# A change to a kernel

A Trainium2 kernel in raw Bass. Each change is traced through the code before it is run; then its result is given, and at the end why.

## The inputs

The reference program's inputs, by name, type and shape:

~~~text
x: float32 [3125, 256]
src: int32 [100000]
dst: int32 [100000]
edge_weight: float32 [100000]
L0_gnn_wq: float32 [256, 256]
L0_gnn_bq: float32 [256]
L0_gnn_wk: float32 [256, 256]
L0_gnn_bk: float32 [256]
L0_gnn_wv: float32 [256, 256]
L0_gnn_bv: float32 [256]
L0_gnn_ws: float32 [256, 256]
L0_gnn_bs: float32 [256]
L0_gnn_we: float32 [1, 1]
L0_gnn_be: float32 [1]
L0_gnn_g1: float32 [256]
L0_gnn_b1: float32 [256]
L0_gnn_g2: float32 [256]
L0_gnn_b2: float32 [256]
L0_gnn_w_ff1: float32 [256, 512]
L0_gnn_b_ff1: float32 [512]
L0_gnn_w_ff2: float32 [512, 256]
L0_gnn_b_ff2: float32 [256]
L0_ffn_router_w: float32 [32, 256]
L0_ffn_router_b: float32 [32]
L0_ffn_W1: float32 [32, 256, 64]
L0_ffn_b1: float32 [32, 64]
L0_ffn_W2: float32 [32, 64, 256]
L0_ffn_b2: float32 [32, 256]
~~~

## The kernel

This version passes the check below. Parts that the changes do not touch are left out, as marked.

~~~python
import concourse.bass as bass
from concourse import mybir
from contextlib import ExitStack
F32 = mybir.dt.float32
F32R = mybir.dt.float32r
BF16 = mybir.dt.bfloat16
I32 = mybir.dt.int32
U32 = mybir.dt.uint32
ALU = mybir.AluOpType
ACT = mybir.ActivationFunctionType
AX = mybir.AxisListType.X
N, D, E = 3125, 256, 100000
FF = 2 * D
NEXP, HID = 32, 64
EPS = 1e-5
RSQRT = float(0x5F3759DF)
NEWTON = 3
P = 128
TILE = 125
NT = N // TILE
KH = D // P
CHUNK = 128
SUB = 2
PC = 8
PP = 98
EROW = PC * CHUNK
NC = PP * PC
SPAN = SUB * CHUNK
PS = PC // SUB
NS = PP * PS
WIN = 5
NW = N // WIN
STEPS = -(-E // SPAN) + NW - 1
GROUP = 2
GC = GROUP * SUB
LOADG = 8
BODY = 2 * LOADG
NG = -(-STEPS // (BODY * GROUP)) * BODY
TURNS = NG // BODY
SLOTS = NG * GROUP
SBLK = SLOTS // P
LO = 128
ROW = NT * LO
DIST = 5
TABW = 2 * CHUNK + 3 * CHUNK // 2
BIG = 1e30
MAGIC = 12582912.0
SHIFT = 30.0
SCALE = float(D) ** -0.5
MT = (N + NEXP * (P - 1)) // P
ZROWS = MT * P // (2 * TURNS)
XROW = HID + 1
W_ROW = KH * HID + D + 1
SCH = [(c, min(512, ROW - c)) for c in range(0, ROW, 512)]
TRG = [(g, min(4, NT - g)) for g in range(0, NT, 4)]
class Order:
    def __init__(self, eng, sem, per=None):
        self.eng, self.sem, self.per, self.base, self.n = eng, sem, per, 0, 0
    def begin(self, t):
        self.base, self.n = t * self.per, 0
    def end(self):
        assert self.n == self.per, (self.n, self.per)
    def __call__(self, ins, mark=None):
        ins.then_inc(self.sem, 1)
        self.n += 1
        self.eng.wait_ge(self.sem, self.base + self.n)
        if mark is not None:
            self.eng.sem_inc(mark, 1)
def gnn_moe(nc, x, src, dst, edge_weight, wq, bq, wk, bk, wv, bv, ws, bs, we, be, g1, b1, g2, b2,
            w_ff1, b_ff1, w_ff2, b_ff2, router_w, router_b, W1, eb1, W2, eb2, out):
    ctx = ExitStack()
    with ctx:
        def sb(name, shape, dt=F32):
            return ctx.enter_context(nc.sbuf_tensor(name, shape, dt))
        def sem(name):
            return ctx.enter_context(nc.semaphore(name))
        def sem2(name):
            return [sem(name + "0"), sem(name + "1")]
        edge_tab = nc.dram_tensor("edge_tab", [NC, TABW], F32)
        term_rows = nc.dram_tensor("term_rows", [3, SLOTS * SUB, CHUNK], BF16)
        dist_dram = nc.dram_tensor("dist_dram", [DIST, LO], BF16)
        last_lin = nc.dram_tensor("last_lin", [NW], U32)
        adj = nc.dram_tensor("adj", [SLOTS * WIN, ROW], F32)
        xs_dram = nc.dram_tensor("xs_dram", [MT * P, D], F32)
        ys_dram = nc.dram_tensor("ys_dram", [MT * P, D], F32)
        w_dram = nc.dram_tensor("w_dram", [NEXP * P, W_ROW], F32)
        q_dram = nc.dram_tensor("q_dram", [NT, P, KH * TILE], F32)
# ... lines 88 to 95 left out
        before = sb("before", [P, P])
# ... lines 97 to 114 left out
        with nc.sbuf_tensor("kT", [P, KH, NT, LO], F32) as kT, nc.sbuf_tensor("tables", [P, KH * ROW], F32) as tables:
# ... lines 116 to 120 left out
        V = V_buf[0:TILE, :].rearrange("p (t d) -> p t d", d=D)
        x1 = sb("x1", [TILE, NT, D])
        ARENA = 19050
        arena = sb("arena", [P, ARENA])
        at = [0]
        def view(cols, rows_=P):
            at[0] += cols
            assert at[0] <= ARENA, at[0]
            return arena[0:rows_, at[0] - cols:at[0]]
        step_space = at[0]
        w_e, neg_e = view(EROW, PP), view(EROW + 1, PP)
        F_e, B_e, t_e, dstf = (view(EROW, PP) for _ in range(4))
        di, si = view(EROW, PP).bitcast(I32), view(EROW, PP).bitcast(I32)
        srcf, hi_e, sq_e, sqh_e = F_e, neg_e, w_e, B_e
        edges_only = at[0]
        tab_e = view(PC * TABW, PP).rearrange("p (k c) -> p k c", k=PC)
        codes_o, vals_o = tab_e[:, :, 0:CHUNK], tab_e[:, :, CHUNK:2 * CHUNK]
        terms_o = tab_e[:, :, 2 * CHUNK:TABW].bitcast(BF16).rearrange("p k (c e) -> p k c e", c=3)
        edges_end = at[0]
        gath = arena[:, 0:SBLK * SUB * TABW].rearrange("p (b u c) -> p b u c", b=SBLK, u=SUB)
        assert SBLK * SUB * TABW <= edges_only
        cmp_o = view(4 * P)
        s_row, o_row, iota_c = view(4 * P), view(4 * P), view(4 * P)
        cmp_s, s_row, o_row, iota_c = (v[:, 0:NS] for v in (cmp_o, s_row, o_row, iota_c))
        diag_flat = view(SBLK * P)
        diag = diag_flat.rearrange("p (b e) -> p b e", b=SBLK)
        s_diag = diag_flat[0:PP, 0:NS]
        e_diag = diag_flat[0:PP, NS:NS + 4 * PP]
        diag_c, diag_e = s_diag.rearrange("p (b e) -> p b e", b=PS), e_diag.rearrange("p (b e) -> p b e", b=4)
        c_row = view(SLOTS)
        code_tab, nval_tab = (tables[:, i * SLOTS * SUB:(i + 1) * SLOTS * SUB] for i in range(2))
        keep_tab = tables[:, 2 * SLOTS * SUB:2 * SLOTS * SUB + SLOTS]
        h = view(2 * D, TILE).rearrange("p (s d) -> p s d", s=2)
        hT, qs = (view(2 * KH * TILE).rearrange("p (s k t) -> p s k t", s=2, k=KH) for _ in range(2))
        at[0] = step_space
        STAGES = 4
        Xs = view(STAGES * GC * TILE).rearrange("p (s k m) -> p s k m", s=STAGES, k=GC)
        Ys = view(STAGES * GC * LO).rearrange("p (s k l) -> p s k l", s=STAGES, k=GC)
        stage = view(STAGES * GROUP * LO).rearrange("p (s k l) -> p s k l", s=STAGES, k=GROUP)
        assert at[0] <= SBLK * SUB * TABW
        at[0] = SBLK * SUB * TABW
        LOADW = LOADG * GC * CHUNK
        dist_rows = view(LOADW)[0:DIST, :].bitcast(BF16).rearrange("p (s c) -> p s c", s=2)
        assert at[0] <= edges_end
        at[0] = 0
        A_sb = view(2 * ROW).rearrange("p (s c) -> p s c", s=2)
        Z = view(2 * ROW).rearrange("p (s c) -> p s c", s=2)
        PT = view(2 * NT * TILE).rearrange("p (s j d) -> p s j d", s=2, j=NT)
        at[0] = 0
        def two(*shape):
            n = 2
            for d in shape:
                n *= d
            v = view(n)
            if len(shape) == 1:
                return v.rearrange("p (s c) -> p s c", s=2)
            return v.rearrange("p (s a c) -> p s a c", s=2, a=shape[0])
        gT, x1T, xfT = two(FF // P, TILE), two(KH, TILE), two(KH, TILE)
        x1c, xf = two(D), two(D)
        x_all = view(NT * D, TILE).rearrange("p (t d) -> p t d", d=D)
        xf_all = x_all
        owner = view(MT * NEXP).rearrange("p (j e) -> p j e", e=NEXP)
        RT = NT * NEXP
        k_flat = kT[:, :, :, :].rearrange("p k j l -> p (k j l)")
        lg, work, hot, total, upto, fresh = (k_flat[:, i * RT:(i + 1) * RT] for i in range(6))
        by_tile = lambda ap: ap.rearrange("p (t e) -> p t e", e=NEXP)
        by_exp = lambda ap: ap.rearrange("p (e t) -> p e t", t=NT)
        ES = 8
        xs, ws_e = (V_buf[:, a:a + ES * n].rearrange("p (s c) -> p s c", s=ES) for a, n in ((0, D), (ES * D, W_ROW + 1)))
        xsT, hid, ys = (view(ES * n).rearrange("p (s c) -> p s c", s=ES) for n in (KH * P, P, D))
        best, exp_of, pos = (view(NT, TILE) for _ in range(3))
        pos_i, own_row, oidx = view(NT, TILE).bitcast(U32), view(MT).bitcast(U32), view(ES).bitcast(U32)
        ntile, tincl, tbase, own = view(NEXP), view(NEXP), view(NEXP), view(MT)
        w1s, w2s = ws_e[:, :, 0:KH * HID], ws_e[:, :, KH * HID:W_ROW]
        fcol = sb("fcol", [P, PS])
        guards = sb("guards", [P, 2])
        cnt = sb("cnt", [P, SBLK])
        cidx = sb("cidx", [P, SUB, SBLK], U32)
# ... lines 199 to 205 left out
        qT = wq_sb[:, :, :].rearrange("p k n -> p (k n)")[:, 0:2 * KH * TILE].rearrange("p (s k t) -> p s k t", s=2, k=KH)
        st0 = tables[0:TILE, KH * ROW - 6 * NT:KH * ROW].rearrange("p (t c) -> p t c", c=6)
        assert 2 * SLOTS * SUB + SLOTS + 7 * NT <= KH * ROW
        st1 = wv_sb[0:TILE, 0, 0:6 * NT].rearrange("p (t c) -> p t c", c=6)
        small_at = [0]
        def small(cols):
            small_at[0] += cols
            return wk_sb[0:TILE, 0, small_at[0] - cols:small_at[0]]
# ... lines 214 to 218 left out
        var, dif = sb("var", [TILE, NT]), sb("dif", [TILE, NT])
        nmr = tables[0:TILE, KH * ROW - 7 * NT:KH * ROW - 6 * NT]
        mx, mxr, nmax, den, rden = (small(n) for n in (8, 1, 2, 2, 2))
        has = small(2)
        yt = ws_sb[0:TILE, 0, :]
        bank = [ctx.enter_context(nc.psum_tensor(f"bank{i}", [P, 512], F32)) for i in range(8)]
        XLOADS = 5
# ... lines 226 to 232 left out
        terms_stored = sem("terms_stored")
        code_set, idx_set, rel_set, tabT_done, tab_set, keep_set = (sem(n) for n in (
            "code_set", "idx_set", "rel_set", "tabT_done", "tab_set", "keep_set"))
        gath_in = [sem(f"gath_in{b}") for b in range(SBLK)]
        last_set, last_stored, last_in, arow_set = (sem(n) for n in ("last_set", "last_stored", "last_in", "arow_set"))
# ... lines 238 to 240 left out
        h_ready, hT_ps, hT_ready, kq_ps, vs_ps, k_ready, q_ready, vs_ready = (sem(n) for n in (
            "h_ready", "hT_ps", "hT_ready", "kq_ps", "vs_ps", "k_ready", "q_ready", "vs_ready"))
        q_stored = sem2("q_stored")
# ... lines 244 to 246 left out
        stored = [sem(f"stored{q}") for q in range(STAGES)]
# ... lines 248 to 265 left out
        NWB = NW // TILE
        NCONST = 8
# ... lines 268 to 273 left out
        def node_tile(v, t):
            return v[:, bass.ds(t, 1), :].rearrange("p t d -> p (t d)")
        R_LAG = 7
        KV_FIRST = 5
        def skewed(eng, front, back, pause=None):
            def pair(i):
                front(2 * i + 1, 1, i)
                back(2 * i, 0, i)
                front(2 * i + 2, 0, i + 1)
                back(2 * i + 1, 1, i)
# ... lines 284 to 292 left out
            back(NT - 1, 0, NT // 2)
        def pipeline(eng, *stages, n=NT, per=2):
            most = max(lag for _, lag in stages)
            begin = -(-(most + per + 1) // per)
            end = n // per
            def at_time(i, r):
                for step, lag in stages:
                    c = r - lag
                    if not (isinstance(i, int) and not 0 <= per * i + c < n):
                        step(per * i + c, c % per, i + c // per)
            for t in range(per * begin):
                at_time(t // per, t % per)
            with eng.Fori(begin, end) as i:
                for r in range(per):
                    at_time(i, r)
            for t in range(per * end, n + most):
                at_time(t // per, t % per)
        def staged(norm_, front, back):
            def step(t, s, u, v):
                if not (isinstance(t, int) and t + 1 >= NT):
                    front(t + 1, 1 - s, v)
                if not (isinstance(t, int) and t + 2 >= NT):
                    norm_(t + 2, s, u + 1)
                back(t, s, u)
# ... lines 317 to 322 left out
        def each(eng, step):
            for t in range(3):
                step(t, t % 2, t // 2)
            with eng.Fori(1, NT // 2) as i:
                step(2 * i + 1, 1, i)
                step(2 * i + 2, 0, i + 1)
        def turns(eng, step):
            def turn(i):
                for j in range(BODY):
                    step(i * BODY + j, j, i)
            turn(0)
            with eng.Fori(1, TURNS - 1) as i:
                turn(i)
            turn(TURNS - 1)
        def wait_from(eng, s, value):
            if not (isinstance(value, int) and value <= 0):
                eng.wait_ge(s, value)
        def product_bank(j):
            return bank[j % 2 + 4 * (j % STAGES // 2)]
        def j_bank(first, s):
            return first + s % 2
# ... lines 344 to 364 left out
        def _(sp):
# ... lines 366 to 386 left out
            for b in range(WIN):
                sp.dma_start(arow0[b:TILE:WIN, :], spread, allow_slow_non_contiguous=True).then_inc(last_in, 16)
            sp.wait_ge(code_set, 1)
            sp.wait_ge(val_set, 1)
# ... lines 391 to 397 left out
            def load_rows(n, s):
                sp.dma_start(dist_rows[2:DIST, s, :], term_rows.ap().rearrange("c i e -> c (i e)")[
                    :, bass.ds(n * LOADW, LOADW)]).then_inc(rows_in[s], 16)
# ... lines 401 to 404 left out
            def put(g, j, i):
                if j % LOADG == 0:
                    sp.dma_start(xs_dram.ap()[bass.ds((2 * i + j // LOADG) * ZROWS, ZROWS), :], zeros[0:ZROWS, 0:D]).then_inc(xs_zeroed, 16)
                if j % LOADG == LOADG - 2 and not (isinstance(i, int) and i == TURNS - 1):
                    sp.wait_ge(dist_done, g + 2)
                    load_rows(2 * i + j // LOADG + 2, j // LOADG)
                sp.wait_ge(sums_ready, g + 1)
                sp.dma_start(adj_v[:, bass.ds(g * GROUP, GROUP), :],
                             stage[0:TILE, j % STAGES, :, :]).then_inc(stored[j % STAGES], 16)
            turns(sp, put)
            def load_q(t, s, u):
                wait_from(sp, q_split, t - 1)
                sp.dma_start(qT[:, s, :, :].rearrange("p k t -> p (k t)"),
                             q_v[:, bass.ds(t, 1), :].rearrange("p t c -> p (t c)")).then_inc(q_in[s], 16)
                if isinstance(t, int):
                    for dst_ap, src_ap in w_parts[2 * t:2 * t + 2]:
                        sp.dma_start(dst_ap, src_ap, allow_slow_non_contiguous=True).then_inc(w_made, 16)
            sp.wait_ge(q_stored[0], 16 * (NT // 2 + 1))
            sp.wait_ge(q_stored[1], 16 * (NT // 2))
            each(sp, load_q)
            sp.wait_ge(x1_ready, NT)
# ... lines 426 to 429 left out
            def load_xs(j, s, u):
                wait_from(sp, xsT_ps, j - ES + 1)
                sp.dma_start(xs[:, s, :], node_tile(xs_v, j)).then_inc(xs_in[s], 16)
            def put_ys(j, s, u):
                sp.wait_ge(ys_set, j + 1)
                sp.dma_start(node_tile(ys_v, j), ys[:, s, :]).then_inc(ys_stored[s], 16)
            pipeline(sp, (load_xs, 0), (put_ys, 6), n=MT, per=ES)
            for i in range(XLOADS):
                c = slice(i * NT // XLOADS, (i + 1) * NT // XLOADS)
# ... lines 439 to 442 left out
        def _(pool):
# ... lines 444 to 446 left out
            pool.wait_ge(pool_ord, 2)
            nc.gpsimd.affine_select(out=ident[:, :], in_=ident[:, :], compare_op=ALU.not_equal, fill=1.0, base=0,
                                    pattern=[[-1, P]], channel_multiplier=1).then_inc(consts_set, 1)
            nc.gpsimd.memset(ones[:, :], 1.0).then_inc(consts_set, 1)
            nc.gpsimd.iota(iota_c[:, :], [[1, PS], [PS, PP]], base=0, channel_multiplier=0,
                           allow_small_or_imprecise_dtypes=True).then_inc(consts_set, 1)
            nc.gpsimd.iota(iota_row[:, :], [[1, P]], base=0, channel_multiplier=0,
                           allow_small_or_imprecise_dtypes=True).then_inc(consts_set, 1)
            nc.gpsimd.iota(step_col[:, :], [[P, SBLK]], base=0, channel_multiplier=1,
                           allow_small_or_imprecise_dtypes=True).then_inc(consts_set, 1)
            nc.gpsimd.iota(win_col[:, :], [[TILE, NWB]], base=0, channel_multiplier=1,
                           allow_small_or_imprecise_dtypes=True).then_inc(consts_set, 1)
            nc.gpsimd.memset(kT[:, :, :, TILE:LO], 0.0).then_inc(consts_set, 1)
            nc.gpsimd.memset(minus_half[:, :], -0.5).then_inc(consts_set, 1)
            pool.wait_ge(kv_params_in, 16 * len(first_params))
            pool.wait_ge(consts_set, NCONST)
            for k in range(KH):
                d = ws_sb[:, k, k * P:(k + 1) * P]
                nc.gpsimd.tensor_tensor(d, d, ident[:, :], ALU.add).then_inc(ws_set, 1)
            nc.gpsimd.affine_select(out=before[:, :], in_=before[:, :], compare_op=ALU.is_gt, fill=0.0, base=0,
                                    pattern=[[1, P]], channel_multiplier=-1).then_inc(ws_set, 1)
            pool.wait_ge(idx_set, 1)
            pool.wait_ge(tab_stored, 16)
            for b in range(SBLK):
                for u in range(SUB):
                    nc.gpsimd.indirect_dma_start(
                        gath[:, b, u, :], None, edge_tab.ap()[:, :],
                        bass.IndirectOffsetOnAxis(ap=cidx[:, u, b:b + 1], axis=0)).then_inc(gath_in[b], 16)
            nc.gpsimd.memset(dist_rows[0:2, :, :], 1.0).then_inc(ones_set, 1)
            pool.wait_ge(arow_set, 1)
            for q in range(STAGES):
                pool.wait_ge(stored[q], 16 * (NG // STAGES))
            def fetch(t, s, u):
                wait_from(pool, p_ready, t - 1)
                nc.gpsimd.tensor_copy(gidx[0:TILE, s:s + 1], arow[0:TILE, bass.ds(t, 1)]).then_inc(gidx_set, 1)
                pool.wait_ge(gidx_set, t + 1)
                pool.sem_inc(pool_mark, 1)
                nc.gpsimd.indirect_dma_start(
                    A_sb[0:TILE, s, :], None, adj.ap()[:, :],
                    bass.IndirectOffsetOnAxis(ap=gidx[0:TILE, s:s + 1], axis=0)).then_inc(a_in[s], 16)
            each(pool, fetch)
            def ffn_offset(t, s, u):
                pool.wait_ge(x1c_set, t + 1)
                pool.sem_inc(pool_mark, 1)
                nc.gpsimd.tensor_tensor(node_tile(x1, t), node_tile(x1, t), row["bf2"][0:TILE, :], ALU.add).then_inc(x1b_set, 1)
            def norm_offset(t, s, u):
                if isinstance(t, int) and t == 0:
                    for i in range(XLOADS):
                        pool.wait_ge(nodes_in[i], 32)
                nc.gpsimd.tensor_tensor(node_tile(x_all, t), node_tile(x_all, t), row["b2"][0:TILE, :], ALU.add).then_inc(xb_set, 1)
            def inverse_spread(rs, mv, s, done, t):
                nc.gpsimd.tensor_scalar_add(rs[:, s:s + 1], mv[:, s, 1:2], EPS).then_inc(done, 1)
                pool.wait_ge(done, 2 * t + 1)
                pool.sem_inc(pool_mark, 1)
                nc.gpsimd.tensor_tensor(rs[:, s:s + 1], rs[:, s:s + 1], minus_half[:, :], ALU.pow).then_inc(done, 1)
            def spread_2(t, s, u):
                pool.wait_ge(mv2_set, t + 1)
                pool.sem_inc(pool_mark, 1)
                inverse_spread(rs2, mv2, s, rs2_set, t)
            def spread_3(t, s, u):
                pool.wait_ge(mv3_set, t + 1)
                pool.sem_inc(pool_mark, 1)
                inverse_spread(rs3, mv3, s, rs3_set, t)
            pool.wait_ge(params_in, 16 * len(params))
            pipeline(pool, (spread_3, 6), (ffn_offset, 0), (spread_2, 4), (norm_offset, 4))
            pool.wait_ge(xs_zeroed, 16 * 2 * TURNS)
            pool.wait_ge(pos_set, 1)
            for t in range(NT):
                nc.gpsimd.indirect_dma_start(xs_dram.ap()[:, :], bass.IndirectOffsetOnAxis(ap=pos_i[:, t:t + 1], axis=0),
                                             xf_all[:, t, :], None).then_inc(xs_stored, 16)
            pool.wait_ge(w_made, 16 * len(w_parts))
            pool.wait_ge(own_set, 1)
            def weights(j, s, u):
                wait_from(pool, o_ps, j - ES + 1)
                nc.gpsimd.tensor_copy(oidx[:, s:s + 1], own_row[:, bass.ds(j, 1)]).then_inc(oidx_set, 1)
                pool.wait_ge(oidx_set, j + 1)
                pool.sem_inc(pool_mark, 1)
                nc.gpsimd.indirect_dma_start(ws_e[:, s, 0:W_ROW], None, w_dram.ap()[:, :],
                                             bass.IndirectOffsetOnAxis(ap=oidx[:, s:s + 1], axis=0)).then_inc(w_in[s], 16)
            pipeline(pool, (weights, 0), n=MT, per=ES)
            for s in range(ES):
                pool.wait_ge(ys_stored[s], 16 * (MT // ES))
            for i in range(XLOADS):
                for t in range(i * NT // XLOADS, (i + 1) * NT // XLOADS):
                    nc.gpsimd.indirect_dma_start(xf_all[:, t, :], None, ys_dram.ap()[:, :],
                                                 bass.IndirectOffsetOnAxis(ap=pos_i[:, t:t + 1], axis=0)).then_inc(gath_in[i], 16)
        @block.scalar
        def _(act):
# ... lines 535 to 544 left out
            def n_norm(t, s, u):
                wait_from(act, hT_ps, t - 1)
                nc.scalar.activation(h[:, s, :], node_tile(V, t), ACT.Identity, bias=nmr[:, bass.ds(t, 1)],
                                     scale=rstd[:, bass.ds(t, 1)]).then_inc(h_ready, 1)
            def n_front(t, s, u):
                act.wait_ge(hT_ps, t + 1)
                wait_from(act, vs_ps, t - 1)
                nc.scalar.copy(hT[:, s, :, :], bank[2 + s][:, 0:KH * TILE].rearrange("p (k t) -> p k t", k=KH)).then_inc(hT_ready, 1)
            def n_back(t, s, u):
# ... lines 554 to 558 left out
                if isinstance(t, int):
                    act.wait_ge(q_ready, 1)
                wait_from(act, q_stored[s], 16 * u)
                for m in range(KH):
                    ins = nc.scalar.activation(qs[:, s, m, :], bank[4 + s][:, (KH + m) * TILE:(KH + m + 1) * TILE], ACT.Identity,
# ... lines 564 to 569 left out
                act.dma_start(q_v[:, bass.ds(t, 1), :].rearrange("p t c -> p (t c)"),
                              qs[:, s, :, :].rearrange("p k t -> p (k t)")).then_inc(q_stored[s], 16)
            step = staged(n_norm, n_front, n_back)
            def turn_of_nodes(i):
                step(2 * i, 0, i, i)
                step(2 * i + 1, 1, i, i + 1)
# ... lines 576 to 587 left out
                def steps(tab):
                    return tab[:, b * SUB * P:(b + 1) * SUB * P].rearrange("p (i u) -> p i u", u=SUB)
# ... lines 590 to 592 left out
            def columns(g, j, i):
                s, q = j % 2, j % STAGES
                act.wait_ge(dist_done, g + 1)
                wait_from(act, prod_done, g - STAGES + 1)
                for k in range(GC):
                    i = g * GC + k
                    ins = nc.scalar.activation(Ys[:, q, k, :], bank[2 + s][:, k * LO:(k + 1) * LO], ACT.Relu,
                                               scale=nval_tab[:, bass.ds(i, 1)])
                ins.then_inc(y_ready, 1)
            turns(act, columns)
            def exps(t, s, b):
                c, n = SCH[b]
                ins = nc.scalar.activation(Z[0:TILE, s, c:c + n], Z[0:TILE, s, c:c + n], ACT.Exp, bias=nmax[:, s:s + 1])
                if b == len(SCH) - 1:
                    ins.then_inc(e_ready, 1)
            def key_parts(b):
                c, n = SCH[b]
                j = slice(c // LO, (c + n) // LO)
                nc.scalar.copy(k_hi[:, :, j, :], kT[:, :, j, :]).then_inc(k_hi_set, 1)
            def query_parts(t, s, u):
                act.wait_ge(q_in[s], 16 * (u + 1))
                wait_from(act, s_ready, len(SCH) * (t - 1))
                nc.scalar.copy(q_hi[:, s, :, :], qT[:, s, :, :]).then_inc(q_hi_set, 1)
# ... lines 616 to 631 left out
            act.wait_ge(k_ready, NT)
            act.wait_ge(sums_ready, NG)
            for b in range(len(SCH)):
                key_parts(b)
# ... lines 636 to 647 left out
            def f_pick(t, s, u):
                act.wait_ge(x1n_set, t + 1)
                wait_from(act, x1T_ps, t - 1)
                nc.scalar.copy(x1c[0:TILE, s, :], node_tile(x1, t)).then_inc(x1c_set, 1)
            def f_copy(t, s, u):
                act.wait_ge(x1T_ps, t + 1)
                wait_from(act, f1_ps, t - 1)
                nc.scalar.copy(x1T[:, s, :, :], bank[s][:, 0:KH * TILE].rearrange("p (k t) -> p k t", k=KH)).then_inc(x1T_set, 1)
            def f_gelu(t, s, u):
                act.wait_ge(f1_ps, t + 1)
                wait_from(act, f2_ps, t - 1)
                for m in range(FF // P):
                    ins = nc.scalar.activation(gT[:, s, m, :], bank[2 + s][:, m * TILE:(m + 1) * TILE], ACT.Gelu_apprx_tanh,
                                               bias=bf1_col[:, m:m + 1])
                ins.then_inc(g_set, 1)
            def r_pick(t, s, u):
                act.wait_ge(xf_set, t + 1)
                wait_from(act, xfT_ps, t - 1)
                nc.scalar.copy(xf[0:TILE, s, :], node_tile(xf_all, t)).then_inc(xfc_set, 1)
            def r_copy(t, s, u):
                act.wait_ge(xfT_ps, t + 1)
                wait_from(act, lg_ps, t - 1)
                nc.scalar.copy(xfT[:, s, :, :], bank[6 + s][:, 0:KH * TILE].rearrange("p (k t) -> p k t", k=KH)).then_inc(xfT_set, 1)
            pipeline(act, (f_pick, 0), (r_copy, R_LAG + 1), (f_gelu, 1), (f_copy, 0), (r_pick, R_LAG))
            act.wait_ge(ones_row, 1)
            def e_copy(j, s, u):
                act.wait_ge(xsT_ps, j + 1)
                wait_from(act, hid_ps, j - ES + 1)
                nc.scalar.copy(xsT[:, s, :], bank[j_bank(0, s)][:, 0:KH * P]).then_inc(xsT_set, 1)
            def e_relu(j, s, u):
                act.wait_ge(hid_ps, j + 1)
                wait_from(act, o_ps, j - ES + 1)
                nc.scalar.activation(hid[0:HID, s, :], bank[j_bank(2, s)][0:HID, 0:P], ACT.Relu,
                                     bias=w2s[0:HID, s, D:D + 1]).then_inc(hid_set, 1)
            pipeline(act, (e_relu, 2), (e_copy, 0), n=MT, per=ES)
        @block.vector
        def _(dve):
            V_ = nc.vector
# ... lines 686 to 690 left out
            def rounded(ap, in_ap, mul, add):
                od(V_.tensor_scalar(ap, in_ap, mul, add, ALU.mult, ALU.add))
                od(V_.tensor_scalar_add(ap, ap, MAGIC))
                od(V_.tensor_scalar_add(ap, ap, -MAGIC))
            def statistics(st, t0=0, t1=NT):
                st = st[:, t0:t1, :]
                mean_, dif_, var_, rstd_ = (v[:, t0:t1] for v in (mean, dif, var, rstd))
                od(V_.tensor_tensor(mean_, st[:, :, 1], st[:, :, 4], ALU.add))
                od(V_.tensor_scalar_mul(mean_, mean_, 0.5))
                od(V_.tensor_tensor(dif_, st[:, :, 1], st[:, :, 4], ALU.subtract))
                od(V_.tensor_tensor(var_, st[:, :, 2], st[:, :, 5], ALU.add))
                od(V_.scalar_tensor_tensor(dif_, dif_, 0.25, dif_, ALU.mult, ALU.mult))
                od(V_.tensor_scalar(var_, var_, 1.0 / D, EPS, ALU.mult, ALU.add))
                od(V_.tensor_tensor(var_, var_, dif_, ALU.add))
                od(V_.tensor_single_scalar(rstd_.bitcast(I32), var_.bitcast(I32), 1, ALU.logical_shift_right))
                od(V_.tensor_scalar(rstd_.bitcast(I32), rstd_.bitcast(I32), -1.0, RSQRT, ALU.mult, ALU.add))
                for _ in range(NEWTON):
                    od(V_.tensor_tensor(dif_, rstd_, rstd_, ALU.mult))
                    od(V_.tensor_tensor(dif_, dif_, var_, ALU.mult))
                    od(V_.tensor_scalar(dif_, dif_, -0.5, 1.5, ALU.mult, ALU.add))
                    od(V_.tensor_tensor(rstd_, rstd_, dif_, ALU.mult))
            def st_tile(st, t):
                return st[:, bass.ds(t, 1), :].rearrange("p t c -> p (t c)")
            def normalised(out_ap, in_ap, t):
                return V_.tensor_scalar(out_ap, in_ap, mean[:, bass.ds(t, 1)], rstd[:, bass.ds(t, 1)],
                                        ALU.subtract, ALU.mult)
# ... lines 717 to 805 left out
            od(V_.scalar_tensor_tensor(pmod[:, :], pmod[:, :], -float(WIN), step_col[:, 0:1], ALU.mult, ALU.add))
            dve.wait_ge(last_in, 16 * WIN)
            od(V_.tensor_copy(arowf[0:TILE, :], arow0[0:TILE, :]))
            od(V_.tensor_scalar_add(arowf[0:TILE, :], arowf[0:TILE, :], pmod[0:TILE, 0:1]))
# ... lines 810 to 815 left out
            V_.tensor_tensor(keep_tab[:, 1:SLOTS], c_row[:, 1:SLOTS], c_row[:, 0:SLOTS - 1],
                             ALU.subtract).then_inc(keep_set, 1)
            dve.wait_ge(keep_set, 1)
            dve.wait_ge(tab_set, SBLK)
            dve.wait_ge(terms_stored, 16 * SUB * SBLK)
            def one_hot(g, s, k):
                cols = slice(k * SUB, (k + 1) * SUB)
                ins = V_.tensor_tensor(Xs[:, s, cols, :], iota_row[:, 0:TILE].unsqueeze(1).to_broadcast([P, SUB, TILE]),
                                       code_tab[:, bass.ds(g * GC + k * SUB, SUB)].unsqueeze(2).to_broadcast([P, SUB, TILE]),
                                       ALU.is_equal)
                if k == GROUP - 1:
                    ins.then_inc(x_ready, 1)
# ... lines 828 to 830 left out
            def sums(g, j, i):
                q = j % STAGES
                dve.wait_ge(prod_done, g + 1)
                wait_from(dve, stored[q], 16 * ((BODY // STAGES) * i + j // STAGES))
                for k in range(GROUP):
                    first = isinstance(g, int) and g == 0 and k == 0
                    if k:
                        dve.wait_ge(sum_ord, g * (GROUP - 1) + k)
                    elif not first:
                        dve.wait_ge(sums_ready, g)
                    prev = stage[0:TILE, q, k - 1, :] if k else stage[0:TILE, (q - 1) % STAGES, GROUP - 1, :]
                    ps = product_bank(j)[0:TILE, k * LO:(k + 1) * LO]
                    if first:
                        ins = V_.tensor_copy(stage[0:TILE, q, k, :], ps)
                    else:
                        ins = V_.scalar_tensor_tensor(stage[0:TILE, q, k, :], prev,
                                                      keep_tab[0:TILE, bass.ds(g * GROUP + k, 1)], ps, ALU.mult, ALU.add)
                    ins.then_inc(sum_ord if k < GROUP - 1 else sums_ready, 1)
                    if not (isinstance(i, int) and i == TURNS - 1 and j > BODY - STAGES):
                        one_hot(g + STAGES - 1, (q - 1) % STAGES, k)
            turns(dve, sums)
            f_ord = Order(dve, front_ord, 1)
            b_ord = Order(dve, back_ord, 6)
            dve.wait_ge(params_in, 16 * len(params))
            def key_rest(b):
                c, n = SCH[b]
                j = slice(c // LO, (c + n) // LO)
                dve.wait_ge(k_hi_set, b + 1)
                V_.tensor_tensor(k_lo[:, :, j, :], kT[:, :, j, :], k_hi[:, :, j, :].bitcast(F32), ALU.subtract).then_inc(k_split, 1)
            def query_rest(t, s, u):
                dve.wait_ge(q_hi_set, t + 1)
                V_.tensor_tensor(q_lo[:, s, :, :], qT[:, s, :, :], q_hi[:, s, :, :].bitcast(F32), ALU.subtract).then_inc(q_split, 1)
            def exclude(t, s, u):
                dve.wait_ge(a_in[s], 16 * (u + 1))
                wait_from(dve, tr_ready, len(TRG) * (t - 1))
                V_.tensor_scalar(Z[0:TILE, s, :], A_sb[0:TILE, s, :], 0.0, -BIG, ALU.is_equal, ALU.mult).then_inc(excluded, 1)
            def guard(t, s, u):
                f_ord.begin(t)
                dve.wait_ge(excluded, t + 1)
                for b, (c, n) in enumerate(SCH):
                    dve.wait_ge(s_ready, len(SCH) * t + b + 1)
                    dve.sem_inc(dve_mark, 1)
                    V_.tensor_tensor_reduce(out=Z[0:TILE, s, c:c + n], in0=bank[b % 4][0:TILE, 0:n], in1=Z[0:TILE, s, c:c + n],
                                            scale=1.0, scalar=-BIG, op0=ALU.add, op1=ALU.max,
                                            accum_out=mx[:, b:b + 1]).then_inc(s_used, 1)
                dve.wait_ge(s_used, len(SCH) * (t + 1))
                f_ord(V_.tensor_reduce(mxr[:, :], mx[:, 0:len(SCH)], AX, ALU.max))
                V_.tensor_scalar(nmax[:, s:s + 1], mxr[:, :], -1.0, SHIFT, ALU.mult, ALU.add).then_inc(nmax_set, 1)
                f_ord.end()
            def weigh(t, s, u):
                dve.wait_ge(e_ready, t + 1)
                V_.tensor_tensor_reduce(out=Z[0:TILE, s, :], in0=Z[0:TILE, s, :], in1=A_sb[0:TILE, s, :], scale=1.0,
                                        scalar=0.0, op0=ALU.mult, op1=ALU.add, accum_out=den[:, s:s + 1]).then_inc(p_ready, 1)
            def back(t, s, u):
                b_ord.begin(t)
                dve.wait_ge(p_ready, t + 1)
                b_ord(V_.tensor_scalar(has[:, s:s + 1], den[:, s:s + 1], 0.0, None, ALU.is_gt))
                b_ord(V_.tensor_scalar_max(rden[:, s:s + 1], den[:, s:s + 1], 1e-37))
                b_ord(V_.reciprocal(rden[:, s:s + 1], rden[:, s:s + 1]))
                dve.wait_ge(attn_done, t + 1)
                V_.scalar_tensor_tensor(yt[:, :], bank[6 + s][0:TILE, 0:D], rden[:, s:s + 1], node_tile(x1, t),
                                        ALU.mult, ALU.add).then_inc(o_used, 1)
                dve.wait_ge(o_used, t + 1)
                b_ord(V_.scalar_tensor_tensor(yt[:, :], row["bv"][0:TILE, :], has[:, s:s + 1], yt[:, :], ALU.mult, ALU.add))
                b_ord(V_.tensor_tensor(node_tile(x1, t), yt[:, :], row["bs"][0:TILE, :], ALU.add), dve_mark)
                b_ord(V_.bn_stats(st_tile(st1, t), node_tile(x1, t)))
                dve.sem_inc(x1_ready, 1)
                b_ord.end()
            for b in range(len(SCH)):
                key_rest(b)
            pipeline(dve, (guard, 1), (back, 3), (query_rest, 0), (weigh, 1), (exclude, 0))
            statistics(st1)
            od(V_.memset(hid[HID:XROW, :, :], 1.0))
            dve.sem_inc(ones_row, 1)
            def x1_scale(t, s, u):
                v = node_tile(x1, t)
                V_.scalar_tensor_tensor(v, v, mean[:, bass.ds(t, 1)], row["g1"][0:TILE, :], ALU.subtract, ALU.mult).then_inc(
                    x1s_set, 1)
            def x1_offset(t, s, u):
                v = node_tile(x1, t)
                dve.wait_ge(x1s_set, t + 1)
                V_.scalar_tensor_tensor(v, v, rstd[:, bass.ds(t, 1)], row["b1"][0:TILE, :], ALU.mult, ALU.add).then_inc(x1n_set, 1)
            def y2_sum(t, s, u):
                dve.wait_ge(f2_ps, t + 1)
                dve.wait_ge(x1b_set, t + 1)
                V_.tensor_tensor(node_tile(x1, t), bank[4 + s][0:TILE, 0:D], node_tile(x1, t), ALU.add).then_inc(y2_used, 1)
            def y2_stats(t, s, u):
                dve.wait_ge(y2_used, t + 1)
                dve.sem_inc(dve_mark, 1)
                V_.bn_stats(st2[:, s, :], node_tile(x1, t)).then_inc(st2_set, 1)
            def y2_var(t, s, u):
                dve.wait_ge(st2_set, t + 1)
                dve.sem_inc(dve_mark, 1)
                V_.bn_aggr(mv2[:, s, :], st2[:, s, :]).then_inc(mv2_set, 1)
            def x2_scale(t, s, u):
                v = node_tile(x1, t)
                dve.wait_ge(rs2_set, 2 * t + 2)
                V_.scalar_tensor_tensor(v, v, mv2[:, s, 0:1], row["g2"][0:TILE, :], ALU.subtract, ALU.mult).then_inc(x2s_set, 1)
            def x2_sum(t, s, u):
                v = node_tile(x1, t)
                dve.wait_ge(x2s_set, t + 1)
                dve.wait_ge(xb_set, t + 1)
                V_.scalar_tensor_tensor(v, v, rs2[:, s:s + 1], node_tile(x_all, t), ALU.mult, ALU.add).then_inc(x2_set, 1)
            def x2_stats(t, s, u):
                dve.wait_ge(x2_set, t + 1)
                dve.sem_inc(dve_mark, 1)
                V_.bn_stats(st3[:, s, :], node_tile(x1, t)).then_inc(st3_set, 1)
            def x2_var(t, s, u):
                dve.wait_ge(st3_set, t + 1)
                wait_from(dve, xf_set, t - 1)
                dve.sem_inc(dve_mark, 1)
                V_.bn_aggr(mv3[:, s, :], st3[:, s, :]).then_inc(mv3_set, 1)
            def r_norm(t, s, u):
                dve.wait_ge(rs3_set, 2 * t + 2)
                V_.tensor_scalar(node_tile(xf_all, t), node_tile(x1, t), mv3[:, s, 0:1], rs3[:, s:s + 1],
                                 ALU.subtract, ALU.mult).then_inc(xf_set, 1)
            def r_logits(t, s, u):
                dve.wait_ge(lg_ps, t + 1)
                V_.tensor_tensor(node_tile(by_tile(lg), t)[0:TILE, :], bank[6 + s][0:TILE, D:D + NEXP], row["rb"][0:TILE, :],
                                 ALU.add).then_inc(lg_set, 1)
            pipeline(dve, (r_logits, R_LAG + 3), (x2_var, 6), (y2_sum, 4), (x1_scale, 0), (x2_scale, 5), (y2_stats, 4), (x1_offset, 0),
                     (x2_sum, 5), (r_norm, 7), (y2_var, 4), (x2_stats, 5))
            dve.wait_ge(lg_set, NT)
            lg_t, work_t, hot_t = (by_tile(ap)[0:TILE] for ap in (lg, work, hot))
            e_bc = iota_row[0:TILE, 0:NEXP].unsqueeze(1).to_broadcast([TILE, NT, NEXP])
            def over_experts(ap):
                return ap[:, :].unsqueeze(2).to_broadcast([TILE, NT, NEXP])
            FAR = 1024.0
# ... lines 959 to 990 left out
            def e_out(j, s, u):
                dve.wait_ge(o_ps, j + 1)
                wait_from(dve, ys_stored[s], 16 * u)
                V_.tensor_scalar_max(ys[:, s, :], bank[j_bank(4, s)][:, 0:D], 0.0).then_inc(ys_set, 1)
# ... lines 995 to 1000 left out
        def _(pe):
# ... lines 1002 to 1004 left out
            def transposed(src_ap, ps):
                for k in range(KH):
                    ins = tr(ps[:, k * TILE:(k + 1) * TILE], src_ap[:, k * P:(k + 1) * P], ident[0:TILE, 0:TILE])
                return ins
            pe.wait_ge(kv_params_in, 16 * len(first_params))
            pe.wait_ge(ws_set, KH)
            def n_front(t, s, u):
                pe.wait_ge(h_ready, t + 1)
                wait_from(pe, hT_ready, t - 1)
                transposed(h[:, s, :], bank[2 + s]).then_inc(hT_ps, 1)
# ... lines 1015 to 1029 left out
            def spread():
                pe.wait_ge(diag_set, 1)
                mm(bank[0][:, 0:NS], ones[0:PP, :], s_diag, start=True, stop=True).then_inc(rows_bc, 1)
                pe.wait_ge(diag_set, 2)
                mm(bank[1][:, 0:4 * PP], ones[0:PP, :], e_diag, start=True, stop=True).then_inc(rows_bc, 1)
# ... lines 1035 to 1053 left out
            pe.wait_ge(ones_set, 1)
            pe.wait_ge(keep_set, 1)
            pe.wait_ge(tab_set, SBLK)
            def distances(g, s, j, loads):
                if j % LOADG == 0:
                    pe.wait_ge(rows_in[j // LOADG], 16 * loads)
                wait_from(pe, y_ready, g - 1)
                for k in range(GC):
                    c = ((j % LOADG) * GC + k) * CHUNK
                    ins = mm(bank[2 + s][:, k * LO:(k + 1) * LO], dist_rows[:, j // LOADG, c:c + CHUNK], dist_rhs[:, :],
                             start=True, stop=True)
                ins.then_inc(dist_done, 1)
            distances(0, 0, 0, 1)
            distances(1, 1, 1, 1)
            def product(g, j, i):
                s = j % 2
                pe.wait_ge(y_ready, g + 1)
                if not (isinstance(i, int) and i == TURNS - 1 and j >= BODY - 2):
                    distances(g + 2, s, (j + 2) % BODY, i + 1 + (j + 2) // BODY)
                pe.wait_ge(x_ready, g + 1)
                wait_from(pe, sums_ready, g - STAGES + 1)
                for k in range(GC):
                    o = product_bank(j)[0:TILE, k // SUB * LO:(k // SUB + 1) * LO]
                    ins = mm(o, Xs[:, j % STAGES, k, :], Ys[:, j % STAGES, k, :], start=(k % SUB == 0), stop=(k % SUB == SUB - 1))
                ins.then_inc(prod_done, 1)
            turns(pe, product)
            pe.wait_ge(sums_ready, NG)
            pe.wait_ge(k_ready, NT)
            def front(t, s, u):
                pe.wait_ge(q_split, t + 1)
                for b, (c, n) in enumerate(SCH):
                    ahead = len(SCH) - 4
                    wait_from(pe, s_used, len(SCH) * t + (b - 3 if b >= 4 else min(b + 1 - ahead, 0)))
                    if isinstance(t, int) and t == 0:
                        pe.wait_ge(k_split, b + 1)
# ... lines 1089 to 1093 left out
                    ins.then_inc(s_ready, 1)
            def back(t, s, u):
                wait_from(pe, o_used, t - 1)
                pe.wait_ge(p_ready, t + 1)
                def weigh(g):
                    j0, n = TRG[g]
                    pe.wait_ge(pt_ready, len(TRG) * t + g + 1)
                    for j in range(j0, j0 + n):
                        ins = mm(bank[6 + s][0:TILE, 0:D], PT[0:TILE, s, j, :], V[:, j, :], start=(j == 0), stop=(j == NT - 1))
                    return ins
                for g, (j0, n) in enumerate(TRG):
                    wait_from(pe, pt_ready, len(TRG) * t + (g - 1 if g >= 2 else 0))
                    for j in range(n):
                        ins = tr(bank[4 + g % 2][0:TILE, j * TILE:(j + 1) * TILE],
                                 Z[0:TILE, s, (j0 + j) * LO:(j0 + j) * LO + TILE], ident[0:TILE, 0:TILE])
                    ins.then_inc(tr_ready, 1)
                    if g:
                        weigh(g - 1)
                weigh(len(TRG) - 1).then_inc(attn_done, 1)
            skewed(pe, front, back)
            pe.wait_ge(s_used, len(SCH) * NT)
# ... lines 1115 to 1117 left out
            def f_tr(t, s, u):
                pe.wait_ge(x1c_set, t + 1)
                wait_from(pe, x1T_set, t - 1)
                transposed(x1c[0:TILE, s, :], bank[s]).then_inc(x1T_ps, 1)
            def f_1(t, s, u):
                pe.wait_ge(x1T_set, t + 1)
                wait_from(pe, g_set, t - 1)
                for m in range(FF // P):
                    for k in range(KH):
                        ins = mm(bank[2 + s][:, m * TILE:(m + 1) * TILE], wf1_sb[:, k, m * P:(m + 1) * P], x1T[:, s, k, :],
                                 start=(k == 0), stop=(k == KH - 1))
                ins.then_inc(f1_ps, 1)
            def f_2(t, s, u):
                pe.wait_ge(g_set, t + 1)
                wait_from(pe, y2_used, t - 1)
                for m in range(FF // P):
                    ins = mm(bank[4 + s][0:TILE, 0:D], gT[:, s, m, :], wf2_sb[:, m, :], start=(m == 0), stop=(m == FF // P - 1))
                ins.then_inc(f2_ps, 1)
            def r_tr(t, s, u):
                pe.wait_ge(xfc_set, t + 1)
                wait_from(pe, lg_set, t - 1)
                transposed(xf[0:TILE, s, :], bank[6 + s]).then_inc(xfT_ps, 1)
            def r_logits(t, s, u):
                pe.wait_ge(xfT_set, t + 1)
                for k in range(KH):
                    ins = mm(bank[6 + s][0:TILE, D:D + NEXP], xfT[:, s, k, :], rw_sb[:, k, :], start=(k == 0), stop=(k == KH - 1))
                ins.then_inc(lg_ps, 1)
# ... lines 1145 to 1155 left out
            def e_tr(j, s, u):
                pe.wait_ge(xs_in[s], 16 * (u + 1))
                wait_from(pe, xsT_set, j - 1)
                for k in range(KH):
                    ins = tr(bank[j_bank(0, s)][:, k * P:(k + 1) * P], xs[:, s, k:D:KH], ident[:, :])
                ins.then_inc(xsT_ps, 1)
            def e_1(j, s, u):
                pe.wait_ge(xsT_set, j + 1)
                pe.wait_ge(w_in[s], 16 * (u + 1))
                wait_from(pe, hid_set, j - 1)
                for k in range(KH):
                    ins = mm(bank[j_bank(2, s)][0:HID, 0:P], w1s[:, s, k * HID:(k + 1) * HID], xsT[:, s, k * P:(k + 1) * P],
                             start=(k == 0), stop=(k == KH - 1))
                ins.then_inc(hid_ps, 1)
            def e_2(j, s, u):
                pe.wait_ge(hid_set, j + 1)
                wait_from(pe, ys_set, j - 1)
                mm(bank[j_bank(4, s)][:, 0:D], hid[0:XROW, s, :], w2s[0:XROW, s, 0:D], start=True, stop=True).then_inc(o_ps, 1)
            pipeline(pe, (e_1, 2), (e_tr, 0), (e_2, 3), n=MT, per=ES)
    return nc
_INS = ['x', 'src', 'dst', 'edge_weight', 'L0_gnn_wq', 'L0_gnn_bq', 'L0_gnn_wk', 'L0_gnn_bk', 'L0_gnn_wv', 'L0_gnn_bv',
# ... lines 1177 to 1179 left out
def kernel(**inputs):
# ... lines 1181 to 1186 left out
    for name in _INS:
        a = _np.ascontiguousarray(inputs[name])
        arrays[f"in_{name}"] = a
        args.append(nc.dram_tensor(f"in_{name}", a.shape, _mybir.dt.from_np(a.dtype), kind="ExternalInput").ap())
    out = nc.dram_tensor("out_0", (3125, 256), _mybir.dt.float32, kind="ExternalOutput").ap()
# ... lines 1192 to 1195 left out
~~~

## The check

Each version is built for the chip and then run in the instruction-level simulator with its race detector on. The run must end, and the outputs must be finite and agree with the reference within bounds. A version can fail by a data race, a semaphore race, a deadlock, NaN or inf, wrong values, a read of memory that it has not written, or a refusal by the build. The simulator fills memory that was never written with NaN and refuses most reads of bytes that still belong to an earlier tile.

## Change 1, to the kernel above

~~~diff
--- before.py
+++ after.py
@@ -162,10 +162,12 @@
         LOADW = LOADG * GC * CHUNK
         dist_rows = view(LOADW)[0:DIST, :].bitcast(BF16).rearrange("p (s c) -> p s c", s=2)
         assert at[0] <= edges_end
+        step_end = at[0]
         at[0] = 0
+        PT = view(2 * NT * TILE).rearrange("p (s j d) -> p s j d", s=2, j=NT)
+        Z = view(2 * ROW).rearrange("p (s c) -> p s c", s=2)
         A_sb = view(2 * ROW).rearrange("p (s c) -> p s c", s=2)
-        Z = view(2 * ROW).rearrange("p (s c) -> p s c", s=2)
-        PT = view(2 * NT * TILE).rearrange("p (s j d) -> p s j d", s=2, j=NT)
+        assert at[0] - 2 * ROW >= step_end
         at[0] = 0
         def two(*shape):
             n = 2
@@ -474,15 +476,21 @@
                         bass.IndirectOffsetOnAxis(ap=cidx[:, u, b:b + 1], axis=0)).then_inc(gath_in[b], 16)
             nc.gpsimd.memset(dist_rows[0:2, :, :], 1.0).then_inc(ones_set, 1)
             pool.wait_ge(arow_set, 1)
+            pool.wait_ge(keep_set, 1)
+            last_group = (2 * TILE // WIN + NS - 2) // GROUP
+            early_rows = (last_group + 1) * GROUP * WIN
             for q in range(STAGES):
-                pool.wait_ge(stored[q], 16 * (NG // STAGES))
+                pool.wait_ge(stored[q], 16 * (last_group // STAGES + 1))
             def fetch(t, s, u):
+                if isinstance(t, int) and t == 2:
+                    for q in range(STAGES):
+                        pool.wait_ge(stored[q], 16 * (NG // STAGES))
                 wait_from(pool, p_ready, t - 1)
                 nc.gpsimd.tensor_copy(gidx[0:TILE, s:s + 1], arow[0:TILE, bass.ds(t, 1)]).then_inc(gidx_set, 1)
                 pool.wait_ge(gidx_set, t + 1)
                 pool.sem_inc(pool_mark, 1)
                 nc.gpsimd.indirect_dma_start(
-                    A_sb[0:TILE, s, :], None, adj.ap()[:, :],
+                    A_sb[0:TILE, s, :], None, adj.ap()[0:early_rows if isinstance(t, int) and t < 2 else SLOTS * WIN, :],
                     bass.IndirectOffsetOnAxis(ap=gidx[0:TILE, s:s + 1], axis=0)).then_inc(a_in[s], 16)
             each(pool, fetch)
             def ffn_offset(t, s, u):
@@ -898,12 +906,16 @@
                 b_ord.end()
             for b in range(len(SCH)):
                 key_rest(b)
-            pipeline(dve, (guard, 1), (back, 3), (query_rest, 0), (weigh, 1), (exclude, 0))
-            statistics(st1)
+            def early_statistics(t, s, u):
+                if isinstance(t, int) and t == NT - 1:
+                    statistics(st1, 0, NT - 2)
+            pipeline(dve, (guard, 1), (back, 3), (early_statistics, 2), (query_rest, 0), (weigh, 1), (exclude, 0))
             od(V_.memset(hid[HID:XROW, :, :], 1.0))
             dve.sem_inc(ones_row, 1)
             def x1_scale(t, s, u):
                 v = node_tile(x1, t)
+                if isinstance(t, int) and t == 3:
+                    statistics(st1, NT - 2, NT)
                 V_.scalar_tensor_tensor(v, v, mean[:, bass.ds(t, 1)], row["g1"][0:TILE, :], ALU.subtract, ALU.mult).then_inc(
                     x1s_set, 1)
             def x1_offset(t, s, u):
~~~

### Trace

1. The hunks in order.
   - Arena: `PT` moves to the bottom, then `Z`, then `A_sb`, with an assert against `step_end`.
   - Pool: it waits for `keep_set`. The `stored[q]` wait is cut to `last_group // STAGES + 1`, and the full wait moves to fetch t=2. Fetches 0 and 1 read only `adj` rows below `early_rows`.
   - Vector: `statistics(st1)` is split into tiles 0..22 inside the pipeline and tiles 23..24 inside `x1_scale(3)`.

2. Constants.
   - NT=25, ROW=3200, NS=392, STEPS=391+624=1015, NG=512, SLOTS=1024, TABW=448.
   - `gath` ends at 8·2·448=7168, and `dist_rows` ends at 7168+4096=11264=`step_end`.
   - After the change `PT` is 0..6250, `Z` is 6250..12650, and `A_sb` is 12650..19050, with slot 0 at 12650..15850 and slot 1 at 15850..19050.
   - The assert holds (12650 ≥ 11264), and 19050 equals ARENA.

3. Are the early rows enough?
   - Tiles 0 and 1 hold windows 0..49. Window 49 can end no later than slot 391+49=440, which is group 220.
   - `last_group`=(50+390)//2=220 and `early_rows`=221·2·5=2210. The largest row is 440·5+4=2204. Group 221 starts at slot 442, row 2210, so later stores are disjoint from the declared source.
   - This takes `adj_v`, which is left out, as slot-major, as the shape `[SLOTS * WIN, ROW]` suggests. The range closes.

4. Is the partial `stored` wait sound?
   - It asks for 16·56=896 on each q. For q=0 the 56th store is group 220; for q=1, 2, 3 it is group 221, 222, 223.
   - Each semaphore has one store in flight, because `sums` waits `stored[q]` ≥ 16·(4i+j//4) before `sums_ready` allows the next one. The Trainium skill's warning about two DMAs sharing a semaphore therefore does not bite.
   - No engine of the step loop waits on Pool in the loop, so the t=2 wait cannot form a cycle there.

5. `PT` slot 1 (3125..6250) now covers `stage` (4048..5072). Could it be written while stores 508..511 still read `stage`?
   - Fetches 0 and 1 no longer wait for those stores.
   - `skewed` prints `front(2i+2)` ahead of `back(2i+1)`, so front(2) precedes back(1) on TensorE. With 7 chunks, front(2) at b=4 waits `s_used` ≥ 14+1, which is guard(2). That needs `excluded` ≥ 3, then `a_in[0]` ≥ 32, then fetch 2, which follows all the stores.
   - The transposes feeding slot 1 come after that. This closes as far as `skewed` is printed.
   - `PT` slot 0 covers `Xs` and part of `Ys`. Their last reads precede `prod_done` 512 and `sums_ready` 512, which TensorE waits for.

6. `Z` covers the tail of `gath` and all of `dist_rows`. `exclude(0)` follows the Vector engine's wait for the last `prod_done`. The distance matmuls were issued before that product, and matmuls complete in program order. Their loads were awaited through `rows_in`. Closed.

7. What did 12650..19050 hold before the early fetch?
   - `edges_only`=1024+1025+4096+2048=8193, and `edges_end`=8193+3584=11777. `cmp_o` ends at 12289, `iota_c` at 13825, `diag_flat` at 14849, `c_row` at 15873, `h` at 16385, `hT` at 16885, and `qs` at 17385.
   - `c_row` is read for `keep_tab`, and the new `keep_set` wait covers that.
   - The printed TensorE reads of `h`, `hT` and the diag tables precede its turns, so the `prod_done` chain into `stored` covers them. ScalarE's writes precede `y_ready`.

8. `qs` (16885..17385) lies inside `A_sb` slot 1. Its reader is a DMA: `act.dma_start(q_v..., qs[:, s, :, :]...).then_inc(q_stored[s], 16)`. Does fetch 1 follow it?
   - `n_back` waits `wait_from(act, q_stored[s], 16 * u)`. At t=23 (s=1, u=11) it covers stores 1..21. At t=24 (s=0, u=12) it covers stores 0..22. The stores of tiles 23 and 24 have no later printed ScalarE wait.
   - The final counts, 16·13 and 16·12, are awaited by SP only after `turns(sp, put)`. Pool's new path waits `arow_set`, `keep_set` and `stored` at 896, and none of these comes from `q_stored`.
   - `columns` on ScalarE can run while a store it issued is still reading `qs`. By the Trainium skill's DMA page, completion is not FIFO per issuing engine.

9. Did the old layout have this hole?
   - `A_sb` sat at 0..6400, away from `qs`. `PT` covered `qs`, and its writes come after SP's `q_stored` wait, `load_q`, `q_in`, the scores, `p_ready` and the transposes. The old overlap was therefore ordered, while the new one skips that chain.
   - Part of `n_back` and the ScalarE lines after `turn_of_nodes` are left out, so an unseen wait there is not judged. Had ScalarE waited for both final counts before `columns`, SP's own wait would already be implied.
   - Fetch 1 writes all 3200 columns on 125 partitions, while the stores read 128 partitions. The overlap is real in bytes.

10. Statistics.
    - `early_statistics(24)` has lag 2 and runs at time 26, in the static tail (24..27), after `back(23)`. It reads tiles 0..22, all written.
    - `x1_scale(3)` is in the static prologue (begin=7) and computes tiles 23..24, after `back(24)`. `x1_scale(0..2)` use ready columns.
    - `od` counts stay static and outside any `Fori`.

11. Later reuse.
    - `x_all` (3024..9424) now overlaps `PT` and `Z`, and `x1_ready` = NT follows every `attn_done`.
    - `hid` (13264..14288) overlaps `A_sb` slot 0, whose last read by `weigh` was awaited through `p_ready`. Both close.

12. Weighing. Row range, store counts, the `stage` overlap and the statistics all hold. The open place is fetch 1 writing `A_sb` slot 1 over `qs` while the stores of tiles 23 and 24 are ordered before it by no printed wait. The values would probably be right in time, because hundreds of groups lie between, but a race detector goes by ordering. The forecast is a data race in SBUF, with doubt left by the unseen ScalarE lines.

Verdict before the run: it fails with a data race (chance of passing: 36 in 100).

### Result

The version failed with a data race.

~~~text
RaceCondition: Single-core race (core 0)
WRITE(arena) without proper synchronization with prior op READ(arena) that updates q_stored0 to 208, but this WRITE only waited on q_stored0 >= 192. Both are SDMA packets (numbered per (queue, engine) ring, over the whole run, in the order their producers registered them): prior is packets on HWDGE queue of Activation (qActDynamicHW) engines 0,1,2,3,4,5,6,7,8,9,10,11,12,13,14,15 (#45 on engine 0); current is packets on SWDGE queue 0 (qPoolDynamic) engines 5,6,7,8,9 (#17 on engine 0): different DMA queues, and nothing but a waited semaphore orders packets across queues. Remedy: wait the earlier [cut]
Prior Instruction I-1815 : ACT DMACopy wait:S[q_ready]>=26 out=[dt.float32@q_dram_set+768000:[[250, 128], [1, 250]]] in=[dt.float32@arena_set+16885:[[19050, 128], [1, 250]]] queue=qActDynamicHW mode=Copy oob_is_err=True cce_op=AluOpType.bypass single_packet=False ant_dge_precooked=True  update:S[q_stored0]+=16
Current Instruction I-710 :  PL DMACopy out=[dt.float32@arena_set+15850:[[19050, 125], [1, 3200]]] in=[dt.float32@adj_set:[[3200, 2210], [1, 3200]], dt.uint32@gidx_set+1:[[2, 125], [1, 1]], R[Pool_last_index_708]] queue=qPoolDynamic mode=Copy oob_is_err=True cce_op=AluOpType.bypass single_packet=False ant_dge_precooked=False  update:S[a_in1]+=16
~~~

## Trying a fix

Step 8 found it. The prior is the ScalarE store of tile 24 from `qs` at 16885, which brings `q_stored0` to 208; the write is fetch 1 into `A_sb` slot 1 at 15850, ordered only after 192. Tile 23's store, which brings `q_stored[1]` to 192, is likewise not waited for on this path. The remedy text is cut.

~~~diff
--- before.py
+++ after.py
@@ -478,4 +478,6 @@
             pool.wait_ge(arow_set, 1)
             pool.wait_ge(keep_set, 1)
+            pool.wait_ge(q_stored[0], 16 * (NT // 2 + 1))
+            pool.wait_ge(q_stored[1], 16 * (NT // 2))
             last_group = (2 * TILE // WIN + NS - 2) // GROUP
             early_rows = (last_group + 1) * GROUP * WIN
~~~

Pool now waits for 208 and 192, the full counts of 13 and 12 stores, before fetch 1 can write over `qs`. No printed increment follows these totals, and the stores wait for nothing that Pool does later, so neither a semaphore race nor a deadlock should come. The arena layout is unchanged. The risk left is a second overlap that the first race hid, such as `PT` over `stage`, whose order rests partly on left-out lines. Chance of passing: 84 in 100.

The patched version passed the check.

The pass confirms that Pool's two waits close the reported race and that no other fault hid behind it in the simulator; the patched version was not run on a chip. The patch cures the fault and keeps the early fetch, the new arena and the split statistics. It orders slightly more than needed: fetch 0 waits too, though its `A_sb` slot 0 (12650..15850) stays clear of `qs`.

## Why change 1 failed

The deciding rule, from the message and the Trainium skill's DMA page, is that only a waited completion semaphore orders DMAs on different queues. Before the change, SP's waits for both final counts stood ahead of `load_q`, and the first writes over `qs` came down that chain. On a chip the order is equally missing, but the stores of groups 0 to 223 are waited for between the two, so an actual overwrite looks unlikely (not run).

The trace in hindsight. Steps 7 and 8 decided it, and both hold. The result settles the doubt in step 9 for slot 0: no left-out ScalarE line supplies the final wait on this path. Tile 23's store in slot 1 looks likewise unordered, but the message does not name it; the patched version waits for that too, and no run tested that wait alone. Step 5 leaned on the partly omitted `skewed` and step 3 on the omitted `adj_v`; the patched version, which keeps both the early fetch and the new layout, supports their closings.

To carry over. When a buffer is moved and its first writer also starts earlier, list every former reader and writer of those bytes, DMA stores included, and check that the new writer's waits, directly or through a chain, cover each one's last access; for a DMA that is its full completion count. A ring wait inside the loop leaves the last store of each slot uncovered.
